# A change to a kernel

A Trainium2 kernel in Tile for eight cores. Each change is traced through the code before it is run; then its result is given, and at the end why.

## The inputs

From the reference program:

~~~python
kernel_name = 'mk_metaformer_d2_conv_nhwc128_02ee6d'
~~~

The reference program's inputs, by name, type and shape, before any split over the cores:

~~~text
x: bfloat16 [1, 256, 256, 128]
L0_conv_ln_scale: bfloat16 [128]
L0_conv_ln_bias: bfloat16 [128]
L0_conv_Wq: bfloat16 [128, 128]
L0_conv_Wk: bfloat16 [128, 128]
L0_conv_Wv: bfloat16 [128, 128]
L0_conv_Wb: bfloat16 [128, 4]
L0_conv_Wg: bfloat16 [128, 128]
L0_conv_Wo: bfloat16 [128, 128]
L0_ffn_W: bfloat16 [128, 128]
L0_ffn_V: bfloat16 [128, 128]
L0_ffn_gamma: bfloat16 [128]
L0_ffn_beta: bfloat16 [128]
L1_conv_ln_w: bfloat16 [128]
L1_conv_ln_b: bfloat16 [128]
L1_conv_W1: bfloat16 [256, 256]
L1_conv_b1: bfloat16 [256]
L1_conv_W2: bfloat16 [64, 64]
L1_conv_b2: bfloat16 [64]
L1_conv_W3: bfloat16 [4, 4]
L1_conv_b3: bfloat16 [4]
L1_conv_We: bfloat16 [128, 128]
L1_conv_be: bfloat16 [128]
L1_ffn_router_w: bfloat16 [128, 8]
L1_ffn_router_b: bfloat16 [8]
L1_ffn_expert_w: bfloat16 [8, 128, 128]
L1_ffn_expert_b: bfloat16 [8, 128]
~~~

## The kernel

This version passes the check below.

~~~python
from concourse import mybir
import concourse.bass as bass
import numpy as np
F32 = mybir.dt.float32
F16 = mybir.dt.float16
BF = mybir.dt.bfloat16
I32 = mybir.dt.int32
AF = mybir.ActivationFunctionType
OP = mybir.AluOpType
AX = mybir.AxisListType
GRP = [list(range(8))]
CS = -7.0
KW = 6
CL = 16
NCH = 512
def input_shard_spec():
    return {"x": (None, ("core_a", "core_b", "hbm"), None, None)}
def _consts():
    g = np.arange(256)
    ah, aw = g // 16, g % 16
    r2 = np.zeros((64, 256), np.float32)
    r2[(ah // 2) * 8 + aw // 2, g] = 1
    k2 = (ah % 2) * 2 + aw % 2
    m2 = (k2[:, None] == k2[None, :]).astype(np.float32)
    r3 = np.zeros((4, 256), np.float32)
    r3[(ah // 8) * 2 + aw // 8, g] = 1
    k3 = (ah % 8) * 8 + aw % 8
    m3 = (k3[:, None] == k3[None, :]).astype(np.float32)
    sel = np.zeros((8, 16), np.float32)
    for r in range(8):
        if r > 0:
            sel[r, r - 1] = 1
            sel[r, 8] = 1
    return r2, m2, r3, m3, sel
class Ker:
    def __init__(self, tc, ins, outs):
        self.tc, self.nc, self.ins, self.out = tc, tc.nc, ins, outs[0]
    def rsqrt(self, pool, v, n, tag):
        nc = self.nc
        yi = pool.tile([128, n], I32, name=tag + "yi")
        nc.vector.tensor_scalar(out=yi[:], in0=v.bitcast(I32), scalar1=1, scalar2=None, op0=OP.logical_shift_right)
        nc.vector.tensor_scalar(out=yi[:], in0=yi[:], scalar1=-1, scalar2=0x5F3759DF, op0=OP.mult, op1=OP.add)
        y = yi[:].bitcast(F32)
        t = pool.tile([128, n], F32, name=tag + "t")
        r = pool.tile([128, n], F32, name=tag + "r")
        for it in range(3):
            nc.vector.tensor_tensor(out=t[:], in0=y, in1=y, op=OP.mult)
            nc.vector.tensor_tensor(out=t[:], in0=t[:], in1=v, op=OP.mult)
            nc.vector.tensor_scalar(out=t[:], in0=t[:], scalar1=-0.5, scalar2=1.5, op0=OP.mult, op1=OP.add)
            nc.vector.tensor_tensor(out=r[:], in0=t[:], in1=y, op=OP.mult)
            y = r[:]
        return r
    def ln_stats(self, pool, src, n, mul, eps, tag):
        nc = self.nc
        st = pool.tile([128, n, 6], F32, name=tag + "st")
        for t in range(n):
            nc.vector.bn_stats(out=st[:, t, :], in_=src[t])
        mean = pool.tile([128, n], F32, name=tag + "mean")
        var = pool.tile([128, n], F32, name=tag + "var")
        d = pool.tile([128, n], F32, name=tag + "d")
        nb = pool.tile([128, n], F32, name=tag + "nb")
        nc.gpsimd.tensor_tensor(out=mean[:], in0=st[:, :, 1], in1=st[:, :, 4], op=OP.add)
        nc.gpsimd.tensor_tensor(out=d[:], in0=st[:, :, 1], in1=st[:, :, 4], op=OP.subtract)
        nc.vector.tensor_tensor(out=var[:], in0=st[:, :, 2], in1=st[:, :, 5], op=OP.add)
        nc.gpsimd.tensor_tensor(out=d[:], in0=d[:], in1=d[:], op=OP.mult)
        nc.vector.tensor_scalar(out=var[:], in0=var[:], scalar1=mul / 128.0, scalar2=eps, op0=OP.mult, op1=OP.add)
        nc.vector.tensor_scalar(out=d[:], in0=d[:], scalar1=0.25 * mul, scalar2=None, op0=OP.mult)
        nc.vector.tensor_tensor(out=var[:], in0=var[:], in1=d[:], op=OP.add)
        nc.gpsimd.tensor_scalar(out=mean[:], in0=mean[:], scalar1=0.5, scalar2=None, op0=OP.mult)
        r = self.rsqrt(pool, var[:], n, tag)
        nc.vector.tensor_tensor(out=nb[:], in0=mean[:], in1=r[:], op=OP.mult)
        nc.vector.tensor_scalar(out=nb[:], in0=nb[:], scalar1=-1.0, scalar2=None, op0=OP.mult)
        return mean, r, nb
    def norm(self, eng, out, in_, mean, r, nb, t):
        nc = self.nc
        if eng == "v":
            nc.vector.tensor_scalar(out=out, in0=in_, scalar1=mean[:, t : t + 1], scalar2=r[:, t : t + 1], op0=OP.subtract, op1=OP.mult)
        else:
            nc.scalar.activation(out=out, in_=in_, func=AF.Identity, scale=r[:, t : t + 1], bias=nb[:, t : t + 1])
    def evac(self, k, out, in_):
        if k % 2 == 0:
            self.nc.vector.tensor_copy(out=out, in_=in_)
        else:
            self.nc.scalar.activation(out=out, in_=in_, func=AF.Copy)
    def run(self):
        tc, nc, ins = self.tc, self.nc, self.ins
        mm = nc.tensor.matmul
        V, S, P = nc.vector, nc.scalar, nc.gpsimd
        r2n, m2n, r3n, m3n, seln = _consts()
        d_r2, d_m2 = nc.inline_tensor(r2n, name="c_r2"), nc.inline_tensor(m2n, name="c_m2")
        d_r3, d_m3 = nc.inline_tensor(r3n, name="c_r3"), nc.inline_tensor(m3n, name="c_m3")
        d_sel = nc.inline_tensor(seln, name="c_sel")
        pid = nc.sync.partition_id()
        with tc.sbuf_pool(name="cst", bufs=1) as cp, tc.psum_pool(name="ps", bufs=2) as pp, tc.sbuf_pool(name="wk", bufs=2) as wk, tc.sbuf_pool(name="big", bufs=1) as bg:
            psM = lambda dt=F32, n=512: pp.tile([128, n], dt, name="o", tag="o")
            psO = psM
            psT = lambda dt=F16, n=1024: pp.tile([128, n], dt, name="m", tag="m", bufs=1)
            psG = lambda: pp.tile([128, 512], F32, name="gr", tag="gram", bufs=1)
            psS = lambda: pp.tile([128, 1024], F32, name="s", tag="s")
            x = bg.tile([128, 32, 2, 128], BF, name="x", tag="X")
            xd = ins["x"][0].rearrange("i (p e) c -> p i e c", e=2)
            for g in range(4):
                nc.sync.dma_start(out=x[:, g * 8 : g * 8 + 8], in_=xd[:, g * 8 : g * 8 + 8])
            def load(nm, shape, view=None):
                t = cp.tile(shape, BF, name="ld_" + nm)
                nc.scalar.dma_start(out=t[:], in_=view if view is not None else ins[nm][:, :])
                return t
            def col(nm, n=128):
                t = cp.tile([n, 1], BF, name="ldc_" + nm)
                nc.scalar.dma_start(out=t[:], in_=ins[nm][:].rearrange("(c o) -> c o", o=1))
                f = cp.tile([n, 1], F32, name="ldf_" + nm)
                P.tensor_copy(out=f[:], in_=t[:])
                return t, f
            Wq, Wk, Wv, Wg, Wo = (load("L0_conv_" + n, [128, 128]) for n in ("Wq", "Wk", "Wv", "Wg", "Wo"))
            Wb = load("L0_conv_Wb", [128, 4])
            _, ls = col("L0_conv_ln_scale")
            lb, _ = col("L0_conv_ln_bias")
            Wf = load("L0_ffn_W", [128, 128])
            Vf = load("L0_ffn_V", [128, 128])
            _, gam = col("L0_ffn_gamma")
            _, bet = col("L0_ffn_beta")
            idf = cp.tile([128, 128], F32, name="idf")
            P.memset(idf[:], 1.0)
            P.affine_select(out=idf[:], in_=idf[:], pattern=[[-1, 128]], compare_op=OP.is_equal, fill=0.0, base=0, channel_multiplier=1)
            idh = cp.tile([128, 128], F16, name="idh")
            idb = cp.tile([128, 128], BF, name="idb")
            V.tensor_copy(out=idh[:], in_=idf[:])
            V.tensor_copy(out=idb[:], in_=idf[:])
            ones32 = cp.tile([128, 32], BF, name="ones32")
            P.memset(ones32[:], 2.0**-73)
            ncs = cp.tile([128, 1], F32, name="ncs")
            P.memset(ncs[:], -CS)
            oneh = cp.tile([128, 128], F16, name="oneh")
            P.memset(oneh[:], 1.0)
            onef = cp.tile([128, 1], F32, name="onef")
            P.memset(onef[:], 1.0)
            sc = 1.0 / 32**0.5
            wq, wk_, wv, wg = (cp.tile([128, 128], F16, name="h" + n) for n in ("wq", "wk", "wv", "wg"))
            wb = cp.tile([128, 4], F16, name="hwb")
            V.tensor_scalar(out=wq[:], in0=Wq[:], scalar1=ls[:], scalar2=sc, op0=OP.mult, op1=OP.mult)
            for a, b_ in ((wk_, Wk), (wv, Wv), (wg, Wg), (wb, Wb)):
                V.tensor_scalar(out=a[:], in0=b_[:], scalar1=ls[:], scalar2=None, op0=OP.mult)
            wo = cp.tile([128, 128], BF, name="hwo")
            V.tensor_scalar(out=wo[:], in0=Wo[:], scalar1=2.0**-73, scalar2=None, op0=OP.mult)
            pq = psM()
            mm(pq[:, 0:1], lhsT=Wq[:], rhs=lb[:], start=True, stop=True)
            mm(pq[:, 1:2], lhsT=Wg[:], rhs=lb[:], start=True, stop=True)
            qb = cp.tile([128, 1], F32, name="qb")
            gb = cp.tile([128, 1], F32, name="gb")
            V.tensor_scalar(out=qb[:], in0=pq[:, 0:1], scalar1=sc, scalar2=None, op0=OP.mult)
            V.tensor_copy(out=gb[:], in_=pq[:, 1:2])
            pv = psM()
            mm(pv[0:1, 0:128], lhsT=lb[:], rhs=Wv[:], start=True, stop=True)
            vb = cp.tile([1, 128], F16, name="vb")
            V.tensor_copy(out=vb[:], in_=pv[0:1, 0:128])
            znT = bg.tile([128, 64, 128], F16, name="znT", tag="A")
            qT = bg.tile([128, 32, 256], F16, name="qT", tag="B")
            kT = bg.tile([128, 32, 256], F16, name="kT", tag="C")
            tg = bg.tile([128, 32, 256], F16, name="tg", tag="E")
            vt = bg.tile([128, 64, 128], F16, name="vt", tag="D")
            bsend = bg.tile([128, 4, 2, 32], F16, name="bsend")
            pb = psG()
            for g in range(4):
                zn = wk.tile([128, 16, 128], F16, name="zn", tag="lnA")
                src = [x[:, g * 8 + t // 2, t % 2, :] for t in range(16)]
                mean, r, nb = self.ln_stats(wk, src, 16, 1 + 1e-5, 1e-11, "ln")
                for t in range(16):
                    self.norm("v" if t % 2 else "a", zn[:, t, :], src[t], mean, r, nb, t)
                for h in range(2):
                    pt = psM(F16, 1024)
                    for t in range(8):
                        nc.tensor.transpose(pt[:, t * 128 : t * 128 + 128], zn[:, h * 8 + t, :], idh[:])
                    t0 = g * 16 + h * 8
                    self.evac(h, znT[:, t0 : t0 + 8, :], pt[:].rearrange("p (t c) -> p t c", t=8))
                for h in range(4):
                    t0 = g * 16 + h * 4
                    pt = psS()
                    for t in range(4):
                        mm(pt[:, t * 128 : t * 128 + 128], lhsT=znT[:, t0 + t, :], rhs=wv[:], start=True, stop=False)
                        mm(pt[:, t * 128 : t * 128 + 128], lhsT=oneh[0:1, :], rhs=vb[:], start=False, stop=True)
                        mm(pb[:, (t0 + t) * 4 : (t0 + t) * 4 + 4], lhsT=znT[:, t0 + t, :], rhs=wb[:], start=True, stop=True)
                    self.evac(h, vt[:, t0 : t0 + 4, :], pt[:, 0:512].rearrange("p (t c) -> p t c", t=4))
            V.tensor_copy(out=bsend[:].rearrange("p h e i -> p i e h"), in_=pb[:, 0:256].rearrange("p (i e h) -> p i e h", i=32, e=2))
            brecv = wk.tile([128, 8, 256], F16, name="brecv", tag="srecv", bufs=1)
            with tc.collective(replica_groups=GRP, shared_outs=[brecv[:]], sems=1) as cc:
                inc = cc.remote_dma_broadcast_einops(brecv[:], bsend[:].rearrange("p h e i -> p (h e i)"), remote_sem=cc.sems[0], repeat="R p f -> S p R f")
                cc.wait_inc(cc.sems[0], inc, acquire=[brecv[:]])
            bT = bg.tile([128, 4, 2, 256], F16, name="bT")
            for h in range(4):
                for ej in range(2):
                    V.tensor_copy(
                        out=bT[:, h, :, ej * 128 : ej * 128 + 128].rearrange("p e (R m) -> p R e m", R=8),
                        in_=brecv[:].rearrange("p R (h e m f) -> p R h e m f", h=4, e=2, m=16)[:, :, h, :, :, ej],
                    )
            znf = znT[:].rearrange("p t c -> p (t c)")
            gsigs = []
            for n in range(16):
                c0 = slice(n * 512, n * 512 + 512)
                pt = psS()
                mm(pt[:, 0:512], lhsT=wq[:], rhs=znf[:, c0], start=True, stop=True)
                mm(pt[:, 512:1024], lhsT=wk_[:], rhs=znf[:, c0], start=True, stop=True)
                V.tensor_scalar(out=qT[:].rearrange("p i j -> p (i j)")[:, c0], in0=pt[:, 0:512], scalar1=qb[:], scalar2=None, op0=OP.add)
                self.evac(n, kT[:].rearrange("p i j -> p (i j)")[:, c0], pt[:, 512:1024])
                pg = psM()
                mm(pg[:], lhsT=wg[:], rhs=znf[:, c0], start=True, stop=True)
                gsig = S.activation(out=tg[:].rearrange("p i j -> p (i j)")[:, c0], in_=pg[:], func=AF.Sigmoid, bias=gb[:])
                gsigs.append(gsig)
            x1 = bg.tile([128, 64, 128], F16, name="x1", tag="F")
            xt = bg.tile([128, CL, NCH + 1], F16, name="xt", tag="G")
            gram = psG()
            nosync = mybir.DependencyInfo(mybir.DependencyClass.NoSync, mybir.DependencyReason.DATA)
            pl_ = S.preload_act_table_set("natural_log_exp_and_others")
            for sg in gsigs:
                tc.add_manual_dep(pl_.ins, sg.ins.name, nosync, reason="table order")
            for i in range(32):
                po = psO()
                for hp in range(2):
                    ps = psS()
                    for h2 in range(2):
                        h = hp * 2 + h2
                        mm(ps[:, h2 * 512 : h2 * 512 + 512], lhsT=idh[:], rhs=bT[:, h].rearrange("p e j -> p (e j)"), start=True, stop=True)
                    for kt in range(2):
                        for h2 in range(2):
                            h = hp * 2 + h2
                            mm(ps[:, h2 * 512 + kt * 256 : h2 * 512 + kt * 256 + 256], lhsT=kT[32 * h : 32 * h + 32, i, kt * 128 : kt * 128 + 128], rhs=qT[32 * h : 32 * h + 32, i, :], start=False, stop=True, skip_group_check=True)
                    pe = wk.tile([128, 2, 2, 256], BF, name="pe", tag="pe", bufs=3)
                    ex = S.activation(out=pe[:].rearrange("p a b c -> p (a b c)"), in_=ps[:], func=AF.Exp, bias=ncs[:])
                    tc.add_manual_dep(ex.ins, pl_.ins.name, nosync, reason="table order")
                    for kt in range(2):
                        for h2 in range(2):
                            h = hp * 2 + h2
                            mm(po[32 * h : 32 * h + 32, 0:256], lhsT=vt[:, i * 2 + kt, 32 * h : 32 * h + 32], rhs=pe[:, h2, kt, :], start=(kt == 0), stop=(kt == 1))
                    for kt in range(2):
                        for h2 in range(2):
                            h = hp * 2 + h2
                            mm(po[32 * h : 32 * h + 32, 256:512], lhsT=ones32[:], rhs=pe[:, h2, kt, :], start=(kt == 0), stop=(kt == 1))
                a = wk.tile([128, 256], F32, name="att")
                V.tensor_scalar(out=a[:], in0=po[:, 256:512], scalar1=2.0**63, scalar2=2.0**-63, op0=OP.min, op1=OP.max)
                S.activation(out=a[:], in_=a[:], func=AF.Ln)
                S.activation(out=a[:], in_=a[:], func=AF.Exp, scale=-1.0)
                V.tensor_tensor(out=a[:], in0=po[:, 0:256], in1=a[:], op=OP.mult)
                o = wk.tile([128, 256], BF, name="oT")
                P.tensor_tensor(out=o[:], in0=tg[:, i, :], in1=a[:], op=OP.mult)
                px = po
                for e in range(2):
                    mm(px[:, e * 128 : e * 128 + 128], lhsT=o[:, e * 128 : e * 128 + 128], rhs=wo[:], start=True, stop=True)
                V.tensor_tensor(out=x1[:, i * 2 : i * 2 + 2, :], in0=px[:, 0:256].rearrange("p (e c) -> p e c", e=2), in1=x[:, i], op=OP.add)
                if i % 4 == 3:
                    i0 = i - 3
                    mean, r, nb = self.ln_stats(wk, [x1[:, i0 * 2 + t, :] for t in range(8)], 8, 1.0, 1e-5, "l2")
                    xn = wk.tile([128, 8, 128], F16, name="xn")
                    for t in range(8):
                        self.norm("v", xn[:, t, :], x1[:, i0 * 2 + t, :], mean, r, nb, t)
                    pt = psT()
                    for t in range(8):
                        tt = i0 * 2 + t
                        nc.tensor.transpose(pt[:, t * 128 : t * 128 + 128], xn[:, t, :], idh[:])
                        mm(gram[:, 0:128], lhsT=xn[:, t, :], rhs=xn[:, t, :], start=(tt == 0), stop=(tt == 63), skip_group_check=True)
                        mm(gram[:, 128:129], lhsT=xn[:, t, :], rhs=oneh[:, 0:1], start=False, stop=(tt == 63), skip_group_check=True)
                    for k in range(4):
                        ii = i0 + k
                        V.tensor_copy(
                            out=xt[:, :, 1 + ii * 16 : 17 + ii * 16].rearrange("p (m e) q -> p e q m", e=2),
                            in_=pt[:, k * 256 : k * 256 + 256].rearrange("p (e q m) -> p e q m", e=2, q=16),
                        )
            NS = 129 + KW // 2
            ssend = wk.tile([128, NS], F32, name="ssend", bufs=1)
            V.tensor_copy(out=ssend[:, 0:129], in_=gram[:, 0:129])
            V.tensor_copy(out=ssend[:, 129:NS].bitcast(F16), in_=xt[:, CL - KW : CL, NCH])
            srecv = wk.tile([128, 8, NS], F32, name="srecv", tag="srecv", bufs=1)
            with tc.collective(replica_groups=GRP, shared_outs=[srecv[:]], sems=1) as cc:
                inc = cc.remote_dma_broadcast_einops(srecv[:], ssend[:], remote_sem=cc.sems[0], repeat="R p f -> S p R f")
                cc.wait_inc(cc.sems[0], inc, acquire=[srecv[:]])
            sel = cp.tile([128, 16], F32, name="sel")
            nc.sync.dma_start(out=sel[:], in_=d_sel[bass.ds(pid, 1), :].broadcast_to([128, 16]))
            hm = wk.tile([128, KW, 8], F32, name="hm")
            V.tensor_tensor(out=hm[:], in0=srecv[:, :, 129:NS].bitcast(F16).rearrange("p r k -> p k r"), in1=sel[:, 0:8].rearrange("p (o r) -> p o r", o=1).broadcast_to([128, KW, 8]), op=OP.mult)
            with nc.allow_low_precision(reason="one-hot pick"):
                V.tensor_reduce(out=xt[:, CL - KW : CL, 0], in_=hm[:], axis=AX.X, op=OP.add)
            gs = wk.tile([128, 129], F32, name="gs", bufs=1)
            V.tensor_reduce(out=gs[:], in_=srecv[:, :, 0:129].rearrange("p r f -> p f r"), axis=AX.X, op=OP.add)
            V.tensor_scalar(out=gs[:], in0=gs[:], scalar1=1.0 / 65536, scalar2=None, op0=OP.mult)
            WfT = cp.tile([128, 128], F32, name="WfT")
            pw = psM(BF, 1024)
            nc.tensor.transpose(pw[:, 0:128], Wf[:], idb[:])
            nc.tensor.transpose(pw[:, 128:256], Vf[:], idb[:])
            V.tensor_copy(out=WfT[:], in_=pw[:, 0:128])
            VT = cp.tile([128, 128], BF, name="VT")
            V.tensor_copy(out=VT[:], in_=pw[:, 128:256])
            p1 = psM()
            mm(p1[:, 0:128], lhsT=gs[:, 0:128], rhs=WfT[:], start=True, stop=True)
            mm(p1[:, 128:129], lhsT=WfT[:], rhs=gs[:, 128:129], start=True, stop=True)
            pr = wk.tile([128, 128], F32, name="pr")
            V.tensor_tensor(out=pr[:], in0=p1[:, 0:128], in1=WfT[:], op=OP.mult)
            mw = wk.tile([128, 1], F32, name="mw")
            V.tensor_copy(out=mw[:], in_=p1[:, 128:129])
            p2 = psM()
            mm(p2[:, 0:1], lhsT=pr[:], rhs=onef[:], start=True, stop=True)
            vv = wk.tile([128, 1], F32, name="vv")
            V.tensor_tensor(out=vv[:], in0=mw[:], in1=mw[:], op=OP.mult)
            V.tensor_tensor(out=vv[:], in0=p2[:, 0:1], in1=vv[:], op=OP.subtract)
            V.tensor_scalar(out=vv[:], in0=vv[:], scalar1=0.0, scalar2=1e-5, op0=OP.max, op1=OP.add)
            ra = self.rsqrt(wk, vv[:], 1, "bn")
            av = wk.tile([128, 1], F32, name="av")
            V.tensor_tensor(out=av[:], in0=ra[:], in1=gam[:], op=OP.mult)
            bb = wk.tile([128, 1], F32, name="bb")
            V.tensor_tensor(out=bb[:], in0=av[:], in1=mw[:], op=OP.mult)
            V.tensor_tensor(out=bb[:], in0=bet[:], in1=bb[:], op=OP.subtract)
            ws = wk.tile([128, 128], F16, name="ws")
            V.tensor_scalar(out=ws[:], in0=Wf[:], scalar1=av[:], scalar2=None, op0=OP.mult)
            pw2 = psM(F16, 1024)
            nc.tensor.transpose(pw2[:, 0:128], ws[:], idh[:])
            wsT = wk.tile([128, 128], F16, name="wsT")
            V.tensor_copy(out=wsT[:], in_=pw2[:, 0:128])
            ys = bg.tile([128, NCH, CL], F16, name="ys", tag="A")
            yw = [wk.tile([128, NCH], F16, name=f"yw{q}", bufs=1) for q in range(2)]
            V.memset(yw[0][:], 0.5)
            for t in range(-KW, CL):
                for gr in range(2):
                    c0 = gr * 256
                    pz = psS()
                    off = 1 if t >= 0 else 0
                    mm(pz[:, 0:256], lhsT=wsT[:], rhs=xt[:, t % CL, off + c0 : off + c0 + 256], start=True, stop=False)
                    k = t + KW
                    prev = yw[k % 2][:, c0 : c0 + 256] if t <= 0 else ys[:, c0 : c0 + 256, t - 1]
                    mm(pz[:, 0:256], lhsT=VT[:], rhs=prev, start=False, stop=True)
                    dst = yw[(k + 1) % 2][:, c0 : c0 + 256] if t < 0 else ys[:, c0 : c0 + 256, t]
                    S.activation(out=dst, in_=pz[:, 0:256], func=AF.Sigmoid, bias=bb[:])
                    if t == -1 and gr == 0:
                        V.tensor_tensor(out=yw[(k + 1) % 2][:, 0:1], in0=yw[(k + 1) % 2][:, 0:1], in1=sel[:, 8:9], op=OP.mult)
            x2 = bg.tile([128, 2, 8, 2, 256], F16, name="x2", tag="B")
            x2t = x2[:].rearrange("p a s b (e c) -> p (a s b e) c", e=2)
            for n in range(8):
                pt = psM(F16, 1024)
                for t in range(8):
                    tt = n * 8 + t
                    i, e = tt // 2, tt % 2
                    nc.tensor.transpose(pt[:, t * 128 : t * 128 + 128], ys[:, i * 16 : i * 16 + 16, :].rearrange("p q m -> p (q m)")[:, e : 256 : 2], idh[:])
                V.tensor_tensor(out=x2t[:, n * 8 : n * 8 + 8, :], in0=pt[:].rearrange("p (t c) -> p t c", t=8), in1=x1[:, n * 8 : n * 8 + 8, :], op=OP.add)
            land2 = nc.dram_tensor("land2", [2, 8, 2, 128, 256], F16)
            with tc.collective(replica_groups=GRP, shared_outs=[land2[:, :, :, :, :]], sems=1) as cc:
                tot = 0
                for al in range(2):
                    for be in range(2):
                        tot += cc.remote_dma_broadcast_einops(land2[be, :, al], x2[:, al, :, be, :], remote_sem=cc.sems[0], rearrange="R p S f -> S R p f")
                cc.wait_inc(cc.sems[0], tot, acquire=[land2[:, :, :, :, :]])
            xg = bg.tile([128, 2, 2, 16, 128], F16, name="xg", tag="C")
            for gt in range(2):
                for be in range(2):
                    nc.sync.dma_start(
                        out=xg[:, gt, be].rearrange("p w c -> p (w c)"),
                        in_=land2[be, gt * 4 : gt * 4 + 4].rearrange("r a p f -> (r a p f)").rearrange("(q f) -> q f", q=128),
                    )
            W1 = [load("L1_conv_W1", [128, 256], None if False else ins["L1_conv_W1"][k * 128 : k * 128 + 128, :]) for k in range(1)]
            W1b = cp.tile([128, 256], BF, name="ld_W1b")
            nc.scalar.dma_start(out=W1b[:], in_=ins["L1_conv_W1"][128:256, :])
            W1 = [W1[0], W1b]
            W2 = load("L1_conv_W2", [64, 64])
            W3 = load("L1_conv_W3", [4, 4])
            We = load("L1_conv_We", [128, 128])
            b1 = cp.tile([128, 2], BF, name="ld_b1")
            nc.scalar.dma_start(out=b1[:], in_=ins["L1_conv_b1"][:].rearrange("(t p) -> p t", p=128), allow_slow_non_contiguous=True)
            b2, _ = col("L1_conv_b2", 64)
            b3, _ = col("L1_conv_b3", 4)
            R2 = cp.tile([64, 256], BF, name="R2")
            P.dma_start(out=R2[:], in_=d_r2[:, :])
            R3 = cp.tile([4, 256], BF, name="R3")
            P.dma_start(out=R3[:], in_=d_r3[:, :])
            mk2 = cp.tile([128, 2, 256], BF, name="mk2")
            P.dma_start(out=mk2[:], in_=d_m2[:, :].rearrange("(t p) g -> p t g", p=128))
            mk3 = cp.tile([128, 2, 256], BF, name="mk3")
            P.dma_start(out=mk3[:], in_=d_m3[:, :].rearrange("(t p) g -> p t g", p=128))
            pa = psM(BF, 1024)
            nc.tensor.transpose(pa[0:64, 0:64], W2[:], idb[0:64, 0:64])
            nc.tensor.transpose(pa[:, 128:256], We[:], idb[:])
            W2T = cp.tile([64, 64], BF, name="W2T")
            V.tensor_copy(out=W2T[:], in_=pa[0:64, 0:64])
            WeT = cp.tile([128, 128], F16, name="WeT")
            V.tensor_copy(out=WeT[:], in_=pa[:, 128:256])
            pu = psM()
            mm(pu[0:64, 0:256], lhsT=W2T[:], rhs=R2[:], start=True, stop=True)
            U2 = cp.tile([64, 256], BF, name="U2")
            V.tensor_copy(out=U2[:], in_=pu[0:64, 0:256])
            pu3 = psM()
            mm(pu3[0:4, 0:256], lhsT=W3[:], rhs=R3[:], start=True, stop=True)
            U3 = cp.tile([4, 256], BF, name="U3")
            V.tensor_copy(out=U3[:], in_=pu3[0:4, 0:256])
            M2 = cp.tile([128, 2, 256], BF, name="M2")
            M3T = cp.tile([128, 2, 256], BF, name="M3T")
            for (R, U, mk, dst) in ((R2, U2, mk2, M2), (R3, U3, mk3, M3T)):
                for t in range(2):
                    pm = psM()
                    mm(pm[:, 0:256], lhsT=R[:, t * 128 : t * 128 + 128], rhs=U[:], start=True, stop=True)
                    V.tensor_tensor(out=dst[:, t, :], in0=pm[:, 0:256], in1=mk[:, t, :], op=OP.mult)
            AT = cp.tile([128, 2, 256], F16, name="AT")
            MT = cp.tile([128, 2, 256], F16, name="MT")
            for (L, Rr, dst) in ((None, M3T, AT), (W1, AT, MT)):
                for t in range(2):
                    pm = psM()
                    for q in range(2):
                        lh = M2[:, q, t * 128 : t * 128 + 128] if L is None else L[q][:, t * 128 : t * 128 + 128]
                        mm(pm[:, 0:256], lhsT=lh, rhs=Rr[:, q, :], start=(q == 0), stop=(q == 1))
                    V.tensor_copy(out=dst[:, t, :], in_=pm[:, 0:256])
            b2e = cp.tile([128, 2], BF, name="b2e")
            pm = psM()
            for t in range(2):
                mm(pm[:, t : t + 1], lhsT=R2[:, t * 128 : t * 128 + 128], rhs=b2[:], start=True, stop=True)
            V.tensor_copy(out=b2e[:], in_=pm[:, 0:2])
            pbc = psM()
            for q in range(2):
                mm(pbc[0:1, 0:256], lhsT=b1[:, q : q + 1], rhs=AT[:, q, :], start=(q == 0), stop=False)
            for q in range(2):
                mm(pbc[0:1, 0:256], lhsT=b2e[:, q : q + 1], rhs=M3T[:, q, :], start=False, stop=False)
            mm(pbc[0:1, 0:256], lhsT=b3[:], rhs=R3[:], start=False, stop=True)
            bc = cp.tile([1, 256], F16, name="bc")
            V.tensor_copy(out=bc[:], in_=pbc[0:1, 0:256])
            pse = psM()
            mm(pse[0:1, 0:128], lhsT=oneh[:, 0:1], rhs=WeT[:], start=True, stop=True)
            sWe = cp.tile([1, 128], F16, name="sWe")
            V.tensor_copy(out=sWe[:], in_=pse[0:1, 0:128])
            beR = cp.tile([1, 128], BF, name="beR")
            nc.scalar.dma_start(out=beR[:], in_=ins["L1_conv_be"][:].rearrange("(o c) -> o c", o=1))
            cbias = cp.tile([128, 2, 128], F32, name="cbias")
            pcb = psM()
            for t in range(2):
                mm(pcb[:, t * 128 : t * 128 + 128], lhsT=bc[:, t * 128 : t * 128 + 128], rhs=sWe[:], start=True, stop=False)
                mm(pcb[:, t * 128 : t * 128 + 128], lhsT=oneh[0:1, :], rhs=beR[:], start=False, stop=True)
            V.tensor_copy(out=cbias[:].rearrange("p t c -> p (t c)"), in_=pcb[:, 0:256])
            def rowb(nm, n=128):
                t = cp.tile([128, n], BF, name="rb_" + nm)
                nc.scalar.dma_start(out=t[:], in_=ins[nm][:].rearrange("(o c) -> o c", o=1).broadcast_to([128, n]))
                return t
            lw = rowb("L1_conv_ln_w")
            lbb = rowb("L1_conv_ln_b")
            u = bg.tile([128, 2, 2, 16, 128], F16, name="u", tag="D")
            xgt = xg[:].rearrange("p a b w c -> p (a b w) c")
            ut = u[:].rearrange("p a b w c -> p (a b w) c")
            for n in range(4):
                src = [xgt[:, n * 16 + t, :] for t in range(16)]
                mean, r, nb = self.ln_stats(wk, src, 16, 1 + 1e-5, 1e-11, "ln")
                h = wk.tile([128, 16, 128], F16, name="h3", tag="lnA")
                for t in range(16):
                    self.norm("v" if t % 2 else "a", h[:, t, :], src[t], mean, r, nb, t)
                V.tensor_tensor(out=h[:], in0=h[:], in1=lw[:].rearrange("p (o c) -> p o c", o=1).broadcast_to([128, 16, 128]), op=OP.mult)
                P.tensor_tensor(out=h[:], in0=h[:], in1=lbb[:].rearrange("p (o c) -> p o c", o=1).broadcast_to([128, 16, 128]), op=OP.add)
                S.activation(out=ut[:, n * 16 : n * 16 + 16, :], in_=h[:], func=AF.Gelu)
                a = n // 2
                P.tensor_tensor(out=xgt[:, n * 16 : n * 16 + 16, :], in0=xgt[:, n * 16 : n * 16 + 16, :], in1=cbias[:, a : a + 1, :].broadcast_to([128, 16, 128]), op=OP.add)
            x3 = bg.tile([128, 2, 2, 16, 128], F16, name="x3", tag="E")
            for b in range(2):
                for w2 in range(8):
                    pm = psS()
                    for k in range(2):
                        for gt in range(2):
                            mm(pm[:, k * 256 : k * 256 + 256], lhsT=u[:, gt, b, w2 * 2 + k, :], rhs=MT[:, gt, :], start=(gt == 0), stop=(gt == 1))
                    mT = wk.tile([128, 2, 2, 128], F16, name="mT")
                    self.evac(1, mT[:].rearrange("p a b c -> p (a b c)"), pm[:, 0:512])
                    pc = psM()
                    for kt in range(2):
                        for k in range(2):
                            c0 = (kt * 2 + k) * 128
                            mm(pc[:, c0 : c0 + 128], lhsT=mT[:, k, kt, :], rhs=WeT[:], start=True, stop=True)
                    V.tensor_tensor(out=x3[:, :, b, w2 * 2 : w2 * 2 + 2, :], in0=pc[:].rearrange("p (a k c) -> p a k c", a=2, k=2), in1=xg[:, :, b, w2 * 2 : w2 * 2 + 2, :], op=OP.add)
            Ew = cp.tile([128, 8, 128], BF, name="Ew")
            nc.scalar.dma_start(out=Ew[:], in_=ins["L1_ffn_expert_w"][:, :, :].rearrange("e d c -> d e c"))
            Eb = load("L1_ffn_expert_b", [8, 128])
            Rw = load("L1_ffn_router_w", [128, 8])
            rb = rowb("L1_ffn_router_b", 8)
            rbt = cp.tile([128, 8], F32, name="rbt")
            P.iota(rbt[:].bitcast(I32), pattern=[[1, 8]], base=0, channel_multiplier=0)
            rbi = cp.tile([128, 8], F32, name="rbi")
            V.tensor_scalar(out=rbi[:], in0=rbt[:].bitcast(I32), scalar1=-1e-6, scalar2=None, op0=OP.mult)
            V.tensor_tensor(out=rbi[:], in0=rbi[:], in1=rb[:], op=OP.add)
            ot = bg.tile([128, 2, 2, 16, 128], BF, name="ot", tag="X")
            ov = self.out[0].rearrange("(k a s b) (aw u f) c -> k b a aw s u (f c)", k=2, a=8, s=8, aw=16, u=2)
            x3t = x3[:].rearrange("p a b w c -> p (a b w) c")
            ott = ot[:].rearrange("p a b w c -> p (a b w) c")
            for n in range(4):
                src = [x3t[:, n * 16 + t, :] for t in range(16)]
                mean, r, nb = self.ln_stats(wk, src, 16, 1.0, 1e-5, "ln")
                xn4 = wk.tile([128, 16, 128], F16, name="xn4", tag="lnA")
                xnT = wk.tile([128, 16, 128], F16, name="xnT")
                for t in range(16):
                    self.norm("v" if t % 2 else "a", xn4[:, t, :], src[t], mean, r, nb, t)
                for q in range(2):
                    pt = psM(F16, 1024)
                    for t in range(8):
                        nc.tensor.transpose(pt[:, t * 128 : t * 128 + 128], xn4[:, q * 8 + t, :], idh[:])
                    self.evac(q, xnT[:, q * 8 : q * 8 + 8, :], pt[:].rearrange("p (t c) -> p t c", t=8))
                pl = psM()
                for t in range(16):
                    mm(pl[:, t * 8 : t * 8 + 8], lhsT=xnT[:, t, :], rhs=Rw[:], start=True, stop=True)
                L = wk.tile([128, 16, 8], F32, name="L")
                D = wk.tile([128, 16, 8], F32, name="D")
                E1 = wk.tile([128, 16, 8], F32, name="E1")
                m1 = wk.tile([128, 16], F32, name="m1")
                bc8 = lambda a_: a_[:].rearrange("p (t o) -> p t o", o=1).broadcast_to([128, 16, 8])
                V.tensor_tensor(out=L[:], in0=pl[:, 0:128].rearrange("p (t e) -> p t e", e=8), in1=rbi[:].rearrange("p (o e) -> p o e", o=1).broadcast_to([128, 16, 8]), op=OP.add)
                V.tensor_reduce(out=m1[:], in_=L[:], axis=AX.X, op=OP.max)
                V.tensor_tensor(out=D[:], in0=L[:], in1=bc8(m1), op=OP.subtract)
                V.tensor_scalar(out=L[:], in0=D[:], scalar1=0.0, scalar2=-1e30, op0=OP.is_ge, op1=OP.mult)
                V.tensor_tensor(out=L[:], in0=L[:], in1=D[:], op=OP.add)
                V.tensor_reduce(out=m1[:], in_=L[:], axis=AX.X, op=OP.max)
                S.activation(out=E1[:], in_=D[:], func=AF.Exp)
                V.tensor_tensor(out=L[:], in0=D[:], in1=bc8(m1), op=OP.is_ge)
                V.tensor_tensor(out=E1[:], in0=E1[:], in1=L[:], op=OP.mult)
                V.tensor_reduce(out=m1[:], in_=E1[:], axis=AX.X, op=OP.add)
                V.reciprocal(out=m1[:], in_=m1[:])
                gt_ = wk.tile([128, 16, 8], F32, name="gates")
                V.tensor_tensor(out=gt_[:], in0=E1[:], in1=bc8(m1), op=OP.mult)
                gh = wk.tile([128, 16, 8], F16, name="gh")
                V.tensor_copy(out=gh[:], in_=gt_[:])
                gT = wk.tile([8, 16, 128], F16, name="gT", tag="xn", bufs=2)
                for q in range(2):
                    pg = psM(F16, 1024)
                    for t in range(8):
                        nc.tensor.transpose(pg[0:8, t * 128 : t * 128 + 128], gh[:, q * 8 + t, :], idh[:])
                    self.evac(q, gT[:, q * 8 : q * 8 + 8, :], pg[0:8, :].rearrange("p (t c) -> p t c", t=8))
                for t4 in range(4):
                    pf = psT(F32, 512)
                    for t1 in range(4):
                        t = t4 * 4 + t1
                        py = psS()
                        for hf in range(2):
                            mm(py[:, hf * 512 : hf * 512 + 512], lhsT=xnT[:, t, :], rhs=Ew[:, hf * 4 : hf * 4 + 4, :].rearrange("p e c -> p (e c)"), start=True, stop=True)
                        yg = wk.tile([128, 8, 128], F16, name="yg", tag="pe", bufs=3)
                        V.tensor_tensor(out=yg[:, 0:4, :], in0=py[:, 0:512].rearrange("p (e c) -> p e c", e=4), in1=gt_[:, t, 0:4].rearrange("p (e o) -> p e o", o=1).broadcast_to([128, 4, 128]), op=OP.mult)
                        for e in range(4, 8):
                            S.activation(out=yg[:, e, :], in_=py[:, e * 128 : e * 128 + 128], func=AF.Copy, scale=gt_[:, t, e : e + 1])
                        fo = pf[:, t1 * 128 : t1 * 128 + 128]
                        for e in range(8):
                            mm(fo, lhsT=idh[:], rhs=yg[:, e, :], start=(e == 0), stop=False)
                        mm(fo, lhsT=gT[:, t, :], rhs=Eb[:], start=False, stop=True)
                    V.tensor_tensor(out=ott[:, n * 16 + t4 * 4 : n * 16 + t4 * 4 + 4, :], in0=pf[:].rearrange("p (t c) -> p t c", t=4), in1=x3t[:, n * 16 + t4 * 4 : n * 16 + t4 * 4 + 4, :], op=OP.add)
                    if t4 % 2 == 1:
                        kt, be, hf = n // 2, n % 2, t4 // 2
                        pc_ = n * 2 + hf
                        rv = bg.tile([128, 8, 1024], BF, name="rv", tag="ABFGAB"[pc_] if pc_ < 6 else "FG"[pc_ - 6])
                        with tc.collective(replica_groups=GRP, shared_outs=[rv[:]], sems=1, stream=f"g{pc_}") as cc:
                            inc = cc.remote_dma_broadcast_einops(rv[:], ot[:, kt, be, hf * 8 : hf * 8 + 8].rearrange("p w c -> p (w c)"), remote_sem=cc.sems[0], repeat="R p f -> S p R f")
                            cc.wait_inc(cc.sems[0], inc, acquire=[rv[:]])
                        for a8 in range(8):
                            nc.sync.dma_start(out=ov[kt, be, a8, :, :, hf], in_=rv[a8 * 16 : a8 * 16 + 16])
def kernel(tc, ins, outs):
    Ker(tc, ins, outs).run()
~~~

## The check

Each version is built for the chip and then run in the instruction-level simulator with its race detector on. The run must end, and the outputs must be finite and agree with the reference within bounds. A version can fail by a data race, a semaphore race, a deadlock, NaN or inf, wrong values, a read of memory that it has not written, or a refusal by the build. The simulator fills memory that was never written with NaN and refuses most reads of bytes that still belong to an earlier tile. Tile gives a tile its slot at its first write; tiles of one tag take their slots in the order in which the code first writes them, while other ready work may be reordered; a deadlock over slots is found when the kernel is built.

## Change 1, to the kernel above

~~~diff
--- before.py
+++ after.py
@@ -43,7 +43,7 @@
         y = yi[:].bitcast(F32)
         t = pool.tile([128, n], F32, name=tag + "t")
         r = pool.tile([128, n], F32, name=tag + "r")
-        for it in range(3):
+        for it in range(2):
             nc.vector.tensor_tensor(out=t[:], in0=y, in1=y, op=OP.mult)
             nc.vector.tensor_tensor(out=t[:], in0=t[:], in1=v, op=OP.mult)
             nc.vector.tensor_scalar(out=t[:], in0=t[:], scalar1=-0.5, scalar2=1.5, op0=OP.mult, op1=OP.add)
@@ -135,11 +135,12 @@
             onef = cp.tile([128, 1], F32, name="onef")
             P.memset(onef[:], 1.0)
             sc = 1.0 / 32**0.5
-            wq, wk_, wv, wg = (cp.tile([128, 128], F16, name="h" + n) for n in ("wq", "wk", "wv", "wg"))
-            wb = cp.tile([128, 4], F16, name="hwb")
+            wq, wk_, wg = (cp.tile([128, 128], F16, name="h" + n) for n in ("wq", "wk", "wg"))
+            wvb = cp.tile([128, 132], F16, name="hwvb")
+            wv, wb = wvb[:, 0:128], wvb[:, 128:132]
             V.tensor_scalar(out=wq[:], in0=Wq[:], scalar1=ls[:], scalar2=sc, op0=OP.mult, op1=OP.mult)
-            for a, b_ in ((wk_, Wk), (wv, Wv), (wg, Wg), (wb, Wb)):
-                V.tensor_scalar(out=a[:], in0=b_[:], scalar1=ls[:], scalar2=None, op0=OP.mult)
+            for a, b_ in ((wk_[:], Wk), (wv, Wv), (wg[:], Wg), (wb, Wb)):
+                V.tensor_scalar(out=a, in0=b_[:], scalar1=ls[:], scalar2=None, op0=OP.mult)
             wo = cp.tile([128, 128], BF, name="hwo")
             V.tensor_scalar(out=wo[:], in0=Wo[:], scalar1=2.0**-73, scalar2=None, op0=OP.mult)
             pq = psM()
@@ -149,17 +150,17 @@
             gb = cp.tile([128, 1], F32, name="gb")
             V.tensor_scalar(out=qb[:], in0=pq[:, 0:1], scalar1=sc, scalar2=None, op0=OP.mult)
             V.tensor_copy(out=gb[:], in_=pq[:, 1:2])
-            pv = psM()
-            mm(pv[0:1, 0:128], lhsT=lb[:], rhs=Wv[:], start=True, stop=True)
-            vb = cp.tile([1, 128], F16, name="vb")
-            V.tensor_copy(out=vb[:], in_=pv[0:1, 0:128])
+            mm(pq[:, 2:3], lhsT=Wv[:], rhs=lb[:], start=True, stop=True)
+            vbc = cp.tile([128, 1], F32, name="vbc")
+            V.tensor_copy(out=vbc[:], in_=pq[:, 2:3])
+            wov = cp.tile([128, 128], F16, name="hwov")
+            V.tensor_scalar(out=wov[:], in0=Wo[:], scalar1=vbc[:], scalar2=None, op0=OP.mult)
             znT = bg.tile([128, 64, 128], F16, name="znT", tag="A")
             qT = bg.tile([128, 32, 256], F16, name="qT", tag="B")
             kT = bg.tile([128, 32, 256], F16, name="kT", tag="C")
             tg = bg.tile([128, 32, 256], F16, name="tg", tag="E")
             vt = bg.tile([128, 64, 128], F16, name="vt", tag="D")
             bsend = bg.tile([128, 4, 2, 32], F16, name="bsend")
-            pb = psG()
             for g in range(4):
                 zn = wk.tile([128, 16, 128], F16, name="zn", tag="lnA")
                 src = [x[:, g * 8 + t // 2, t % 2, :] for t in range(16)]
@@ -176,20 +177,20 @@
                     t0 = g * 16 + h * 4
                     pt = psS()
                     for t in range(4):
-                        mm(pt[:, t * 128 : t * 128 + 128], lhsT=znT[:, t0 + t, :], rhs=wv[:], start=True, stop=False)
-                        mm(pt[:, t * 128 : t * 128 + 128], lhsT=oneh[0:1, :], rhs=vb[:], start=False, stop=True)
-                        mm(pb[:, (t0 + t) * 4 : (t0 + t) * 4 + 4], lhsT=znT[:, t0 + t, :], rhs=wb[:], start=True, stop=True)
-                    self.evac(h, vt[:, t0 : t0 + 4, :], pt[:, 0:512].rearrange("p (t c) -> p t c", t=4))
-            V.tensor_copy(out=bsend[:].rearrange("p h e i -> p i e h"), in_=pb[:, 0:256].rearrange("p (i e h) -> p i e h", i=32, e=2))
+                        c0 = (t // 2) * 512 + (t % 2) * 132
+                        mm(pt[:, c0 : c0 + 132], lhsT=znT[:, t0 + t, :], rhs=wvb[:], start=True, stop=True)
+                    pt4 = pt[:].rearrange("p (a f) -> p a f", a=2)[:, :, 0:264].rearrange("p a (b c) -> p a b c", b=2)
+                    self.evac(h, vt[:, t0 : t0 + 4, :].rearrange("p (a b) c -> p a b c", a=2), pt4[:, :, :, 0:128])
+                    self.evac(h + 1, bsend[:].rearrange("p h e i -> p i e h")[:, t0 // 2 : t0 // 2 + 2], pt4[:, :, :, 128:132])
             brecv = wk.tile([128, 8, 256], F16, name="brecv", tag="srecv", bufs=1)
             with tc.collective(replica_groups=GRP, shared_outs=[brecv[:]], sems=1) as cc:
                 inc = cc.remote_dma_broadcast_einops(brecv[:], bsend[:].rearrange("p h e i -> p (h e i)"), remote_sem=cc.sems[0], repeat="R p f -> S p R f")
                 cc.wait_inc(cc.sems[0], inc, acquire=[brecv[:]])
-            bT = bg.tile([128, 4, 2, 256], F16, name="bT")
+            bT = bg.tile([128, 2, 4, 256], F16, name="bT")
             for h in range(4):
                 for ej in range(2):
                     V.tensor_copy(
-                        out=bT[:, h, :, ej * 128 : ej * 128 + 128].rearrange("p e (R m) -> p R e m", R=8),
+                        out=bT[:, :, h, ej * 128 : ej * 128 + 128].rearrange("p e (R m) -> p R e m", R=8),
                         in_=brecv[:].rearrange("p R (h e m f) -> p R h e m f", h=4, e=2, m=16)[:, :, h, :, :, ej],
                     )
             znf = znT[:].rearrange("p t c -> p (t c)")
@@ -212,28 +213,27 @@
             pl_ = S.preload_act_table_set("natural_log_exp_and_others")
             for sg in gsigs:
                 tc.add_manual_dep(pl_.ins, sg.ins.name, nosync, reason="table order")
-            for i in range(32):
-                po = psO()
-                for hp in range(2):
-                    ps = psS()
-                    for h2 in range(2):
-                        h = hp * 2 + h2
-                        mm(ps[:, h2 * 512 : h2 * 512 + 512], lhsT=idh[:], rhs=bT[:, h].rearrange("p e j -> p (e j)"), start=True, stop=True)
-                    for kt in range(2):
-                        for h2 in range(2):
-                            h = hp * 2 + h2
-                            mm(ps[:, h2 * 512 + kt * 256 : h2 * 512 + kt * 256 + 256], lhsT=kT[32 * h : 32 * h + 32, i, kt * 128 : kt * 128 + 128], rhs=qT[32 * h : 32 * h + 32, i, :], start=False, stop=True, skip_group_check=True)
-                    pe = wk.tile([128, 2, 2, 256], BF, name="pe", tag="pe", bufs=3)
-                    ex = S.activation(out=pe[:].rearrange("p a b c -> p (a b c)"), in_=ps[:], func=AF.Exp, bias=ncs[:])
-                    tc.add_manual_dep(ex.ins, pl_.ins.name, nosync, reason="table order")
-                    for kt in range(2):
-                        for h2 in range(2):
-                            h = hp * 2 + h2
-                            mm(po[32 * h : 32 * h + 32, 0:256], lhsT=vt[:, i * 2 + kt, 32 * h : 32 * h + 32], rhs=pe[:, h2, kt, :], start=(kt == 0), stop=(kt == 1))
-                    for kt in range(2):
-                        for h2 in range(2):
-                            h = hp * 2 + h2
-                            mm(po[32 * h : 32 * h + 32, 256:512], lhsT=ones32[:], rhs=pe[:, h2, kt, :], start=(kt == 0), stop=(kt == 1))
+            pes, pos = {}, {}
+            def scores(i, kt):
+                ps = psS()
+                for g2 in range(2):
+                    mm(ps[:, g2 * 512 : g2 * 512 + 512], lhsT=idh[:], rhs=bT[:, kt, g2 * 2 : g2 * 2 + 2].rearrange("p h j -> p (h j)"), start=True, stop=True)
+                for h in (0, 2, 1, 3):
+                    mm(ps[:, h * 256 : h * 256 + 256], lhsT=kT[32 * h : 32 * h + 32, i, kt * 128 : kt * 128 + 128], rhs=qT[32 * h : 32 * h + 32, i, :], start=False, stop=True, skip_group_check=True)
+                pe = pes[i, kt] = wk.tile([128, 4, 256], BF, name="pe", tag="pe", bufs=4)
+                ex = S.activation(out=pe[:].rearrange("p a c -> p (a c)"), in_=ps[:], func=AF.Exp, bias=ncs[:])
+                tc.add_manual_dep(ex.ins, pl_.ins.name, nosync, reason="table order")
+            def values(i, kt):
+                pe = pes.pop((i, kt))
+                if kt == 0:
+                    pos[i] = psO()
+                po = pos[i]
+                for h in range(4):
+                    mm(po[32 * h : 32 * h + 32, 0:256], lhsT=vt[:, i * 2 + kt, 32 * h : 32 * h + 32], rhs=pe[:, h, :], start=(kt == 0), stop=(kt == 1))
+                for h in range(4):
+                    mm(po[32 * h : 32 * h + 32, 256:512], lhsT=ones32[:], rhs=pe[:, h, :], start=(kt == 0), stop=(kt == 1))
+            def finish_row(i):
+                po = pos.pop(i)
                 a = wk.tile([128, 256], F32, name="att")
                 V.tensor_scalar(out=a[:], in0=po[:, 256:512], scalar1=2.0**63, scalar2=2.0**-63, op0=OP.min, op1=OP.max)
                 S.activation(out=a[:], in_=a[:], func=AF.Ln)
@@ -241,28 +241,61 @@
                 V.tensor_tensor(out=a[:], in0=po[:, 0:256], in1=a[:], op=OP.mult)
                 o = wk.tile([128, 256], BF, name="oT")
                 P.tensor_tensor(out=o[:], in0=tg[:, i, :], in1=a[:], op=OP.mult)
-                px = po
+                return po, o
+            def project(i, po, o):
                 for e in range(2):
-                    mm(px[:, e * 128 : e * 128 + 128], lhsT=o[:, e * 128 : e * 128 + 128], rhs=wo[:], start=True, stop=True)
-                V.tensor_tensor(out=x1[:, i * 2 : i * 2 + 2, :], in0=px[:, 0:256].rearrange("p (e c) -> p e c", e=2), in1=x[:, i], op=OP.add)
-                if i % 4 == 3:
-                    i0 = i - 3
-                    mean, r, nb = self.ln_stats(wk, [x1[:, i0 * 2 + t, :] for t in range(8)], 8, 1.0, 1e-5, "l2")
-                    xn = wk.tile([128, 8, 128], F16, name="xn")
-                    for t in range(8):
-                        self.norm("v", xn[:, t, :], x1[:, i0 * 2 + t, :], mean, r, nb, t)
-                    pt = psT()
-                    for t in range(8):
-                        tt = i0 * 2 + t
-                        nc.tensor.transpose(pt[:, t * 128 : t * 128 + 128], xn[:, t, :], idh[:])
-                        mm(gram[:, 0:128], lhsT=xn[:, t, :], rhs=xn[:, t, :], start=(tt == 0), stop=(tt == 63), skip_group_check=True)
-                        mm(gram[:, 128:129], lhsT=xn[:, t, :], rhs=oneh[:, 0:1], start=False, stop=(tt == 63), skip_group_check=True)
-                    for k in range(4):
-                        ii = i0 + k
-                        V.tensor_copy(
-                            out=xt[:, :, 1 + ii * 16 : 17 + ii * 16].rearrange("p (m e) q -> p e q m", e=2),
-                            in_=pt[:, k * 256 : k * 256 + 256].rearrange("p (e q m) -> p e q m", e=2, q=16),
-                        )
+                    ce = slice(e * 128, e * 128 + 128)
+                    mm(po[:, ce], lhsT=tg[:, i, ce], rhs=wov[:], start=True, stop=False)
+                    mm(po[:, ce], lhsT=o[:, ce], rhs=wo[:], start=False, stop=True)
+                V.tensor_tensor(out=x1[:, i * 2 : i * 2 + 2, :], in0=po[:, 0:256].rearrange("p (e c) -> p e c", e=2), in1=x[:, i], op=OP.add)
+            def ln2(i0):
+                st = wk.tile([128, 8, 6], F32, name="l2st")
+                for t in range(8):
+                    V.bn_stats(out=st[:, t, :], in_=x1[:, i0 * 2 + t, :])
+                mean, var, d = (wk.tile([128, 8], F32, name="l2" + n_) for n_ in ("mean", "var", "d"))
+                P.tensor_tensor(out=mean[:], in0=st[:, :, 1], in1=st[:, :, 4], op=OP.add)
+                P.tensor_tensor(out=d[:], in0=st[:, :, 1], in1=st[:, :, 4], op=OP.subtract)
+                P.tensor_tensor(out=var[:], in0=st[:, :, 2], in1=st[:, :, 5], op=OP.add)
+                P.tensor_tensor(out=d[:], in0=d[:], in1=d[:], op=OP.mult)
+                P.tensor_scalar(out=mean[:], in0=mean[:], scalar1=0.5, scalar2=None, op0=OP.mult)
+                P.tensor_scalar(out=d[:], in0=d[:], scalar1=32.0, scalar2=128.0 * 1e-5, op0=OP.mult, op1=OP.add)
+                P.tensor_tensor(out=var[:], in0=var[:], in1=d[:], op=OP.add)
+                S.activation(out=var[:], in_=var[:], func=AF.Ln, scale=1.0 / 128)
+                S.activation(out=var[:], in_=var[:], func=AF.Exp, scale=-0.5)
+                xn = wk.tile([128, 8, 129], F16, name="xn", tag="xn", bufs=2)
+                P.memset(xn[:, :, 128:129], 1.0)
+                for t in range(8):
+                    eng = V if t % 2 else P
+                    eng.tensor_scalar(out=xn[:, t, 0:128], in0=x1[:, i0 * 2 + t, :], scalar1=mean[:, t : t + 1], scalar2=var[:, t : t + 1], op0=OP.subtract, op1=OP.mult)
+                return xn
+            def tr2(i0, xn):
+                pt = psT()
+                for t in range(8):
+                    tt = i0 * 2 + t
+                    nc.tensor.transpose(pt[:, t * 128 : t * 128 + 128], xn[:, t, 0:128], idh[:])
+                    mm(gram[:, 0:129], lhsT=xn[:, t, 0:128], rhs=xn[:, t, :], start=(tt == 0), stop=(tt == 63), skip_group_check=True)
+                for k in range(4):
+                    ii = i0 + k
+                    V.tensor_copy(
+                        out=xt[:, :, 1 + ii * 16 : 17 + ii * 16].rearrange("p (m e) q -> p e q m", e=2),
+                        in_=pt[:, k * 256 : k * 256 + 256].rearrange("p (e q m) -> p e q m", e=2, q=16),
+                    )
+            fin, lns = {}, {}
+            for u in range(64 + 16):
+                i, kt = u // 2, u % 2
+                if i < 32:
+                    scores(i, kt)
+                if 2 <= u < 66:
+                    values((u - 2) // 2, u % 2)
+                if kt == 1 and 0 <= i - 1 < 32:
+                    fin[i - 1] = finish_row(i - 1)
+                if kt == 0 and 0 <= i - 3 < 32:
+                    project(i - 3, *fin.pop(i - 3))
+                    if (i - 3) % 4 == 3:
+                        lns[i - 6] = ln2(i - 6)
+                if kt == 1 and (i - 8) in lns:
+                    tr2(i - 8, lns.pop(i - 8))
+            assert not lns and not fin
             NS = 129 + KW // 2
             ssend = wk.tile([128, NS], F32, name="ssend", bufs=1)
             V.tensor_copy(out=ssend[:, 0:129], in_=gram[:, 0:129])
@@ -523,7 +556,7 @@
                         py = psS()
                         for hf in range(2):
                             mm(py[:, hf * 512 : hf * 512 + 512], lhsT=xnT[:, t, :], rhs=Ew[:, hf * 4 : hf * 4 + 4, :].rearrange("p e c -> p (e c)"), start=True, stop=True)
-                        yg = wk.tile([128, 8, 128], F16, name="yg", tag="pe", bufs=3)
+                        yg = wk.tile([128, 8, 128], F16, name="yg", tag="pe", bufs=4)
                         V.tensor_tensor(out=yg[:, 0:4, :], in0=py[:, 0:512].rearrange("p (e c) -> p e c", e=4), in1=gt_[:, t, 0:4].rearrange("p (e o) -> p e o", o=1).broadcast_to([128, 4, 128]), op=OP.mult)
                         for e in range(4, 8):
                             S.activation(out=yg[:, e, :], in_=py[:, e * 128 : e * 128 + 128], func=AF.Copy, scale=gt_[:, t, e : e + 1])
~~~

### Trace

1. Hunks in order.
 - `rsqrt`: loop count 3 to 2.
 - Weights: `wv`, `wb` become slices of `wvb` [128,132] F16.
 - V bias: `pv`/`vb` are replaced by `pq[:, 2:3]`, `vbc`, and `wov` [128,128] F16.
 - V projection: `pb` (tag "gram") is gone. One 132-column matmul per t goes into `psS` at `c0`, with two evacuations, to `vt` and `bsend`.
 - `bT` becomes [128,2,4,256], indexed key half first.
 - The attention loop becomes `scores`, `values`, `finish_row`, `project`, `ln2`, `tr2`, driven by `u` in 0..79. `pe` has bufs=4, `xn` is 129 wide, and `gram` takes one matmul per t.
 - `yg` on tag "pe" has bufs=4.

2. `rsqrt`. Are two Newton steps enough? The seed error is about 3e-2, then about 2e-3, then about 5e-6 relative. The F16 stores that follow are coarser than that. `r` is written in iteration 0 from `yi` and rewritten in place in iteration 1, as a plain elementwise update. No fault here.

3. V bias. `mm(pq[:, 2:3], lhsT=Wv[:], rhs=lb[:]...)` gives the per-channel bias on partitions. Softmax weights sum to 1, so the bias adds `vb[c]` to the attention output. After the gate it contributes `tg[c]*vb[c]*Wo[c,:]`, which is `tg` times `wov`, with `scalar1=vbc[:]` scaling the rows of `Wo`. `o` carries 2^73 from `ones32`, cancelled in `wo`; `wov` is unscaled and `tg` is too. The algebra holds.

4. V projection layout. `c0` for t=0..3 is 0, 132, 512, 644. The ends are 132, 264, 644 and 776, so no write crosses a 512-column bank, and every group is start and stop in one matmul. `pt4` is [128,2,2,132] with t = 2a+b. The `bsend` view `p i e h` sliced from `t0 // 2` has i advancing with a and e with b, and shape [128,2,2,4] on both sides. For t0=60 the slice is 30:32. `evac(h)` and `evac(h + 1)` use ScalarE and VectorE on one bank; Tile serializes two engines on one bank of a tensor. All 64 tiles are written before the collective reads `bsend`.

5. `bT`. The write `bT[:, :, h, ej*128...]` viewed `p R e m` matches the input's R, e, m. The read `bT[:, kt, g2*2 : g2*2+2]` yields heads 2g2 and 2g2+1, 512 columns. `ps` columns h*256 then put heads 0,1 in bank 0 and heads 2,3 in bank 1. That agrees with `pe[:, h, :]`.

6. Row tiles in `scores`. Order (0, 2, 1, 3): head 0 uses partitions 0-31 into bank 0, head 2 uses 64-95 into bank 1, head 1 uses 32-63 into bank 0. Could head 1 still overlap head 0 in bank 0? The Trainium skill's PSUM page says different row tiles must not access the same bank at the same time, and that TensorE accesses are not guarded by the chip. Earlier, each bank got a single row tile's 32-row matmuls. Nothing printed makes head 1 wait for head 0 beyond queue order. This remains a real hazard on the chip; whether the simulator's detector models two TensorE row tiles is not shown.

7. Slots of tag "o" (2 bufs, 1 bank each). Row r is first written at u=2r+2, finished at 2r+3, projected at 2r+6. Row r+2 is first written also at u=2r+6, in `values`, before `project(r)` in the code. Does this deadlock? `project(0)` needs `po` 0, `o` 0, `tg`, `wov`, `wo`, `x` and `x1`, nothing from row 2. While the row-2 write waits for a slot, `project(0)` is other ready work and may be issued, which frees the slot. `oT`: row r+2's `o` comes at u=2r+7, after `project(r)`. `pe` with 4 slots: two trips of lag use at most three. No cycle shows up. PSUM banks: o 2, m 1, gram 1, s 4, total 8.

8. Written bits in `values`. `po` is [128,512] F32, 2048 bytes, exactly one bank. At row 0, kt=0, head 0:
 - `mm(po[0:32, 0:256], ..., start=True, stop=False)` clears quadrant 0 of the bank and sets bits on columns 0-255.
 - `mm(po[0:32, 256:512], lhsT=ones32[:], ..., start=True, stop=False)` then clears the bits of the same quadrant over the whole 2 KiB, columns 0-255 included, and sets 256-511.

 At u=3, kt=1, the value matmul has `start=False` on columns 0:256. Are those bits still set? Per the skill's PSUM page, a second start in the same bank and quadrant clears the first group's bits, and its next non-start matmul overwrites. So the kt=0 partial sum of the numerator is replaced by the kt=1 product alone. Columns 256:512 keep their bits and do accumulate both halves.

9. Does any line close this? The replaced code ran value kt=0 and kt=1 before either ones matmul, so the value group was complete when the ones start cleared it. The new code splits by kt: `values(i,0)` issues both starts, `values(i,1)` both continuations, on every head and every row; row 15 at u=32,33 and row 31 at u=64,65 run identically. Same-bank TensorE work stays in queue order, so no schedule escapes. No memset or re-seed lies between.

10. Size of the damage. Up to the factor 2^73 of step 3, `a` becomes (sum over the keys of the kt=1 half of p*v) / (sum over all 256 p). The keys of the kt=0 half vanish from the numerator in every row and head. That is finite and of the order of the attention term itself; it enters `x1`, then the statistics, the scan and the output.

11. `project`. Each e does start with `wov`, then accumulates `wo`, before the next e's start. In that order group e=0 is complete when e=1 clears the bank. F16 pairs with F16 and BF with BF.

12. `ln2`. (M2a+M2b+32*d²+128e-5)/128 equals variance plus eps; Ln then Exp by -0.5 gives the reciprocal root. Pool touches only SBUF. `xn[:, :, 128:129]` is memset to 1 before the `gram` read, and `gram[:, 0:129]` starts once at tt=0.

13. Driver. `ln2(i-6)` runs at i=6,10,...,34 and `tr2(i-8)` at i=8,...,36, within u<80, so the assert holds. The columns of `xt` that `ssend` reads are complete before `ssend`.

14. Weighing. The lost numerator half (steps 8-10) is certain on every schedule and finite. The row-tile overlap (step 6) is only possible and may not be modelled. Matmuls in `values` lack `skip_group_check`, so a group check could object earlier, but its behaviour is not printed. The forecast is finite outputs that disagree with the reference.

Verdict before the run: it gives wrong values (chance of passing: 5 in 100).

### Result

The version failed with a data race.

~~~text
concourse.bass_interp.WorkerRaceCondition: Worker process crashed during simulation: 1 (exit code 1), 3 (exit code 1), 4 (exit code 1), 5 (exit code 1), 6 (exit code 1), 7 (exit code 1), 8 (exit code 1)
Worker 1 raised bass_rust.PsumBankConflict: PSUM bank conflict (core 0): PE WRITE(s_772) and the earlier PE WRITE(s_772) both use PSUM bank 2, partitions 0-31, and nothing orders them: the earlier instruction is PE instruction #364 and engine PE is only synchronized with PE instructions through #354. PSUM collision: two Tensor Engine matmuls from different row tiles (stationary operands at SBUF partitions 0 and 32, tiling mode 32x128) write the same PSUM bank quadrant (partitions 0-127 and 0-127) without ordering. The PE array runs different row tiles of one tiling mode concurrently; on trn2 t [cut]
Prior Instruction I-775 :  PE Matmult out=[dt.float32@s_772_set:[[1024, 128], [1, 256]]] in=[dt.float16@qT_184_set:[[8192, 32], [1, 256]], dt.float16@kT_185_set:[[8192, 32], [1, 128]]] start_tensor_calc=False stop_tensor_calc=True tile_size=(32, 128) tile_position=(0, 0) ldweights=False  layer=timed_kernel
Current Instruction I-777 :  PE Matmult out=[dt.float32@s_772_set+256:[[1024, 128], [1, 256]]] in=[dt.float16@qT_184_set+262144:[[8192, 32], [1, 256]], dt.float16@kT_185_set+262144:[[8192, 32], [1, 128]]] start_tensor_calc=False stop_tensor_calc=True tile_size=(32, 128) tile_position=(32, 0) ldweights=False  layer=timed_kernel
Prior Instruction Traceback:
File "kernel.py", line 578, in kernel
Ker(tc, ins, outs).run()
File "kernel.py", line 287, in run
scores(i, kt)
File "kernel.py", line 222, in scores
mm(ps[:, h * 256 : h * 256 + 256], lhsT=kT[32 * h : 32 * h + 32, i, kt * 128 : kt * 128 + 128], rhs=qT[32 * h : 32 * h + 32, i, :], start=False, stop=True, skip_group_check=True)
E
~~~

## Trying a fix

Step 6 found it: I-775 and I-777 are heads 0 and 1, row tiles (0, 0) and (32, 0), both in bank 2 of `s_772`. Each bank must again hold one head. Iterating head pairs supplies that, and also closes the lost numerator of steps 8 and 9.

~~~diff
--- before.py
+++ after.py
@@ -187,9 +187,9 @@
                 inc = cc.remote_dma_broadcast_einops(brecv[:], bsend[:].rearrange("p h e i -> p (h e i)"), remote_sem=cc.sems[0], repeat="R p f -> S p R f")
                 cc.wait_inc(cc.sems[0], inc, acquire=[brecv[:]])
-            bT = bg.tile([128, 2, 4, 256], F16, name="bT")
+            bT = bg.tile([128, 4, 2, 256], F16, name="bT")
             for h in range(4):
                 for ej in range(2):
                     V.tensor_copy(
-                        out=bT[:, :, h, ej * 128 : ej * 128 + 128].rearrange("p e (R m) -> p R e m", R=8),
+                        out=bT[:, h, :, ej * 128 : ej * 128 + 128].rearrange("p e (R m) -> p R e m", R=8),
                         in_=brecv[:].rearrange("p R (h e m f) -> p R h e m f", h=4, e=2, m=16)[:, :, h, :, :, ej],
                     )
@@ -215,22 +215,29 @@
                 tc.add_manual_dep(pl_.ins, sg.ins.name, nosync, reason="table order")
             pes, pos = {}, {}
-            def scores(i, kt):
+            def scores(i, hp):
                 ps = psS()
-                for g2 in range(2):
-                    mm(ps[:, g2 * 512 : g2 * 512 + 512], lhsT=idh[:], rhs=bT[:, kt, g2 * 2 : g2 * 2 + 2].rearrange("p h j -> p (h j)"), start=True, stop=True)
-                for h in (0, 2, 1, 3):
-                    mm(ps[:, h * 256 : h * 256 + 256], lhsT=kT[32 * h : 32 * h + 32, i, kt * 128 : kt * 128 + 128], rhs=qT[32 * h : 32 * h + 32, i, :], start=False, stop=True, skip_group_check=True)
-                pe = pes[i, kt] = wk.tile([128, 4, 256], BF, name="pe", tag="pe", bufs=4)
-                ex = S.activation(out=pe[:].rearrange("p a c -> p (a c)"), in_=ps[:], func=AF.Exp, bias=ncs[:])
+                for h2 in range(2):
+                    h = hp * 2 + h2
+                    mm(ps[:, h2 * 512 : h2 * 512 + 512], lhsT=idh[:], rhs=bT[:, h].rearrange("p e j -> p (e j)"), start=True, stop=True)
+                for kt in range(2):
+                    for h2 in range(2):
+                        h = hp * 2 + h2
+                        mm(ps[:, h2 * 512 + kt * 256 : h2 * 512 + kt * 256 + 256], lhsT=kT[32 * h : 32 * h + 32, i, kt * 128 : kt * 128 + 128], rhs=qT[32 * h : 32 * h + 32, i, :], start=False, stop=True, skip_group_check=True)
+                pe = pes[i, hp] = wk.tile([128, 2, 2, 256], BF, name="pe", tag="pe", bufs=4)
+                ex = S.activation(out=pe[:].rearrange("p a b c -> p (a b c)"), in_=ps[:], func=AF.Exp, bias=ncs[:])
                 tc.add_manual_dep(ex.ins, pl_.ins.name, nosync, reason="table order")
-            def values(i, kt):
-                pe = pes.pop((i, kt))
-                if kt == 0:
+            def values(i, hp):
+                pe = pes.pop((i, hp))
+                if hp == 0:
                     pos[i] = psO()
                 po = pos[i]
-                for h in range(4):
-                    mm(po[32 * h : 32 * h + 32, 0:256], lhsT=vt[:, i * 2 + kt, 32 * h : 32 * h + 32], rhs=pe[:, h, :], start=(kt == 0), stop=(kt == 1))
-                for h in range(4):
-                    mm(po[32 * h : 32 * h + 32, 256:512], lhsT=ones32[:], rhs=pe[:, h, :], start=(kt == 0), stop=(kt == 1))
+                for kt in range(2):
+                    for h2 in range(2):
+                        h = hp * 2 + h2
+                        mm(po[32 * h : 32 * h + 32, 0:256], lhsT=vt[:, i * 2 + kt, 32 * h : 32 * h + 32], rhs=pe[:, h2, kt, :], start=(kt == 0), stop=(kt == 1))
+                for kt in range(2):
+                    for h2 in range(2):
+                        h = hp * 2 + h2
+                        mm(po[32 * h : 32 * h + 32, 256:512], lhsT=ones32[:], rhs=pe[:, h2, kt, :], start=(kt == 0), stop=(kt == 1))
             def finish_row(i):
                 po = pos.pop(i)
~~~

Each score bank now takes 32-row matmuls of one row tile only, and in each quadrant the value group is finished before the ones start clears its bits. Tile sizes, slot counts and the driver stay as they were in the version that built, so no new slot cycle is expected. What remains is a fault in the parts the run had not reached, such as `project`, `ln2` or `tr2`, or in the accuracy of two Newton steps. The algebra of those holds, so a pass is likely. Chance of passing: 85 in 100.

The patched version passed the check.

The pass confirms that head pairs satisfy the check. The patch cures both faults without added waits; neither mend was run alone, and the patched version was not run on a chip. It gives up units of one key half over all four heads, and the `bT` layout. In the text before the patch, "bank 2 of `s_772`" is inexact: it is PSUM bank 2, the first of that tile's two. "Each bank must again hold one head" is stricter than the rule: synchronization between the two row tiles' writes would satisfy it too.

## Why change 1 failed

The Trainium skill's PSUM page gives the rule: different row tiles may not access one bank at once, and software must order them. Queue order does not, since row tiles run concurrently. Before the change, `h2 * 512 + kt * 256` gave each bank one row tile. A chip would be harmed: the page measures error 1004 for such writes at four or more columns, and these are 256 wide. Not run on a chip.

The trace in hindsight. Step 6 reached the pair, "head 0 uses partitions 0-31 into bank 0 ... head 1 uses 32-63 into bank 0", and cited the rule. It then left open whether the detector models the pair, and step 14 called it "only possible". The hazard had already been judged real on the chip, so it deserved more weight than an open question. The verdict of wrong values named the wrong failure: nothing printed orders the two writes on any schedule, and they occur at u=0, before any output comparison.

Steps 8 to 10 describe a second, separate fault: the ones matmul's start clears the value group's bits between kt=0 and kt=1. By the PSUM page it is real, but no run showed it, because the race stopped the simulation first. The patched version does not have it: `values(i, hp)` finishes both `kt` of the numerator of its two heads before their ones matmuls, and the other pair lies in other quadrants.

Step 7 closed the `po` slot question by possible reordering, and the runs bear it out: a deadlock over slots is found at the build, and the failing version got into simulation. The patched version still writes row r+2 before `project(r)` in the code, and it passed.

To carry over. When a change, such as this regrouping of heads, alters which matmuls share a PSUM bank, list for each bank the start partition of every K<128 stationary operand. Two different row tiles of one tiling mode writing one bank and quadrant with nothing ordering them is a fault, and issue order alone does not cure it.
